# A change to a kernel

A Trainium2 kernel in raw Bass. Each change is traced through the code before it is run; then its result is given, and at the end why.

## The kernel

This version passes the check below. Parts that the changes do not touch are left out, as marked.

~~~python
from contextlib import ExitStack
import concourse.bass as bass
from concourse import mybir
F32 = mybir.dt.float32
F32R = mybir.dt.float32r
BF16 = mybir.dt.bfloat16
U32 = mybir.dt.uint32
I32 = mybir.dt.int32
ALU = mybir.AluOpType
ACT = mybir.ActivationFunctionType
AX = mybir.AxisListType
P = 128
EPS = 1e-5
ROUTER_TEMP = 1.5
MASKED = -1e30
PAIRS = 8
TOP = 2
BLOCKS = 2
ROWS = BLOCKS * P
WBUFS = 4
YBUFS = 4
FIN = 4
NO_TOKEN = 1e6
def postln_block(nc, x, wq, wk, wv, bq, bk, bv, wo, bo, gamma, beta, router_wt, w1, w2, out):
    SEQS, S, D = x.shape
    TILES = S // P
    HD = wq.shape[1]
    HEADS = 2 * PAIRS
    DH = HD // HEADS
    E = router_wt.shape[1]
    HID = w1.shape[1] // E
    CH = HID // P
    assert (S, D, DH, E, CH, TILES) == (256, P, 64, PAIRS, 4, 2)
    QUADS = PAIRS // 2
    LAST = SEQS * QUADS
    SCALE = DH ** -0.5
    TOKENS = SEQS * S
    CAP = TOKENS + ROWS
    TAIL = ROWS + 3 * S
    LINE = D + 5
    TOK, SLOT, GATE, MORE, KEEP = D, D + 1, D + 2, D + 3, D + 4
    NJ = (TOP * TOKENS + E * (ROWS - 1)) // ROWS
    COUNTED = SEQS - 3
    NJ1 = -(-(TOP * COUNTED * S - E * (ROWS - 1)) // ROWS)
    STEPS_PER_EXPERT = -(-TOKENS // ROWS)
    FINS = TOKENS // P // FIN
    queue = nc.dram_tensor("queue", (E * CAP + ROWS, LINE), F32, kind="Internal").ap()
    y_tok = nc.dram_tensor("y_tok", (TOP * TOKENS, D), F32, kind="Internal").ap()
    with ExitStack() as ctx:
        def sb(name, shape, dt=F32):
            return ctx.enter_context(nc.sbuf_tensor(name, shape, dt))
        def psum(name, shape):
            return ctx.enter_context(nc.psum_tensor(name, shape, F32))
        def sem(name):
            return ctx.enter_context(nc.semaphore(name))
        f_y = sb("f_y", [P, FINS, TOP, FIN * D])
        early_use = f_y[:].rearrange("p f k d -> p (f k d)")
        wqkv_raw = early_use[:, 0:3 * HD].rearrange("p (i c) -> p i c", i=3)
        ot = early_use[:, 3 * HD:3 * HD + 2 * PAIRS * S].rearrange("p (a c t) -> p a c t", a=2, c=PAIRS)
        v = early_use[:, 7 * HD:7 * HD + TILES * HD].rearrange("p (k c) -> p k c", k=TILES)
        wqkv_hi = sb("wqkv_hi", [P, 3, HD], F32R)
        wqkv_lo = sb("wqkv_lo", [P, 3, HD], F32R)
# ... lines 63 to 138 left out
        t_past = sb("t_past", [P, NJ1, E])
        t_expert = sb("t_expert", [P, NJ])
# ... lines 141 to 165 left out
        ps_s = psum("ps_s", [P, 2, 2, 512])
        ps_a = psum("ps_a", [P, 2, 512])
        ps_b = psum("ps_b", [P, 512])
        ps_f = psum("ps_f", [P, 512])
        x_loaded = [sem("x_loaded_even"), sem("x_loaded_odd")]
        attn_w_loaded = [sem("attn_w_loaded_first"), sem("attn_w_loaded_second")]
        small_loaded = sem("small_loaded")
        wo_loaded = sem("wo_loaded")
        spare_zeroed = sem("spare_zeroed")
# ... lines 175 to 178 left out
        attn_w_hi = sem("attn_w_hi")
        attn_w_lo = sem("attn_w_lo")
# ... lines 181 to 195 left out
        pt_first_done = sem("pt_first_done")
        v_done = sem("v_done")
        xt_hi_done = sem("xt_hi_done")
        xnt_done = sem("xnt_done")
# ... lines 200 to 203 left out
        probs_done = sem("probs_done")
        res_done = sem("res_done")
        xt_lo_done = sem("xt_lo_done")
# ... lines 207 to 257 left out
        def expert_out(j, i):
            return (ps_b if j % 2 == 0 else ps_a[:, 1])[:, i * P:(i + 1) * P]
        def logits_at(n):
            if n < SEQS:
                return ps_s[:, 1, 0, 384:384 + TILES * E]
            return ps_a[:, 1, 0:TILES * E] if n == SEQS else ps_f[:, 256:256 + TILES * E]
        def ranks_at(n):
            return ps_s[:, 1, 0, 384:384 + (TILES + 1) * E] if n < SEQS else ps_f[:, 384:384 + (TILES + 1) * E]
        def projection_at(n, i):
            return ps_f[:, 0:D] if n < SEQS else ps_f[:, i * D:(i + 1) * D]
        def sequences(step):
            for n in range(SEQS):
                for q in range(QUADS):
                    step(n, q, n * QUADS + q)
        MID = range(1, SEQS)
        LATE = range(2, SEQS)
        @block.sync
        def _(sp):
            for n in range(2):
                sp.dma_start(x_raw[:, n], x[n].rearrange("(i p) d -> p i d", p=P)).then_inc(x_loaded[n], 16)
            for half in range(2):
                cols = slice(half * 512, (half + 1) * 512)
                for i, w in enumerate((wq, wk, wv)):
                    sp.dma_start(wqkv_raw[:, i, cols], w[:, cols]).then_inc(attn_w_loaded[half], 16)
            sp.dma_start(wo_sb[:], wo.rearrange("p (c d) -> p c d", c=PAIRS)).then_inc(wo_loaded, 16)
            sp.wait_ge(consts_ready, 1)
            sp.dma_start(queue[E * CAP:E * CAP + ROWS].rearrange("(i p) d -> p i d", p=P),
                         empty[:, 0:BLOCKS]).then_inc(spare_zeroed, 16)
            def step(n, q, d):
                if q == 0 and 1 <= n < SEQS - 1:
                    sp.wait_ge(xt_ready, n)
                    sp.wait_ge(xb_done, n)
                    sp.dma_start(x_raw[:, (n + 1) % 2], x[n + 1].rearrange("(i p) d -> p i d", p=P)
                                 ).then_inc(x_loaded[(n + 1) % 2], 16)
                if q == 3 and n == SEQS - 2:
                    sp.wait_ge(tail_done, 1)
                    for e in range(E):
                        tail = sp.value_load(t_tail[0:1, e:e + 1], min_val=0, max_val=E * CAP - TAIL)
                        sp.dma_start(queue[bass.ds(tail, TAIL), :].rearrange("(p i) d -> p (i d)", p=P),
                                     empty[:].rearrange("p i d -> p (i d)")).then_inc(tails_zeroed, 16)
            sequences(step)
            def load_weights(j):
                buf = j % WBUFS
                if j >= WBUFS:
                    sp.wait_ge(m_rows_ready, j - WBUFS + 1)
                col = sp.value_load(tab_w[0:1, j:j + 1], min_val=0, max_val=(E - 1) * HID)
                sp.dma_start(m_w1[:, buf, :], w1[:, bass.ds(col, HID)]).then_inc(m_w_loaded[buf], 16)
                sp.dma_start(m_w2[:, buf, :], w2[:, bass.ds(col, HID)]).then_inc(m_w_loaded[buf], 16)
# ... lines 306 to 342 left out
        def _(pool):
# ... lines 344 to 381 left out
            LINKS = 8
# ... lines 383 to 420 left out
            def residual_input(n):
                pool.wait_ge(bo_done, 1)
                if n >= 1:
                    pool.wait_ge(res_done, n * TILES)
                pool.wait_ge(x_loaded[n % 2], (n // 2 + 1) * 16)
                for i in range(TILES):
                    ins = pool.tensor_tensor(xb[:, i, :], x_raw[:, n % 2, i, :], bo_sb[:], ALU.add)
                ins.then_inc(xb_done, 1)
            def step(n, q, d):
                if q == 3 and n in MID:
                    norm(n)
                if q == 3 and n < SEQS:
                    residual_input(n)
                if q == 3 and n in LATE:
                    send_tokens(n)
# ... lines 436 to 458 left out
        def _(act):
# ... lines 460 to 462 left out
            def evacuate_qk(d, pair):
                c = d % QUADS * 2 + pair
                act.wait_ge(qk_ready, d * 2 + pair + 1)
                act.activation(qk[:, pair, 0, :], ps_a[:, pair, 0:S], ACT.Identity, bias=bq_sb[:, c:c + 1])
                act.activation(qk[:, pair, 1, :], ps_a[:, pair, S:2 * S], ACT.Identity, bias=bk_sb[:, c:c + 1]
                               ).then_inc(qk_done, 1)
            def evacuate_second_v(count, half):
                act.wait_ge(v_ready, count)
                act.activation(v[:, 1, half * 512:(half + 1) * 512], ps_f[:], ACT.Copy).then_inc(v_done, 1)
            def exponentials(d, pair, h):
                row = probs[:, d % 2, pair, h, :]
                act.wait_ge(max_done, d * 4 + pair * 2 + h + 1)
                act.activation(row[:, 0:2 * P], row[:, 0:2 * P], ACT.Exp, scale=-1.0,
                               bias=neg_max[:, pair, h, 0:1], accum_out=sums[:, d % 2, pair, h, 0:1])
                act.activation(row[:, 2 * P:3 * P], row[:, 2 * P:3 * P], ACT.Exp, scale=-1.0,
                               bias=neg_max[:, pair, h, 1:2], accum_out=sums[:, d % 2, pair, h, 1:2]
                               ).then_inc(exp_done, 1)
            act.wait_ge(xt_ready, 1)
            act.activation(xt_hi[:, 0, :], ps_f[:, 0:S], ACT.Copy).then_inc(xt_hi_done, 1)
            act.wait_ge(small_loaded, 16 * 7)
            act.wait_ge(biases_ready, 1)
            evacuate_qk(0, 0)
            evacuate_qk(0, 1)
            def router_exponentials(n):
                act.wait_ge(r_diff_done, n - 1)
                act.activation(r_exp[:], r_diff[:], ACT.Exp, scale=1.0 / ROUTER_TEMP).then_inc(r_exp_done, 1)
            def copy_outputs(d):
                par, first = (d - 2) // QUADS % 2, (d - 2) % QUADS * 2
                act.wait_ge(o_ready, d - 1)
                act.activation(ot[:, par, first:first + 2, :].rearrange("p c t -> p (c t)"), ps_b[:], ACT.Copy
                               ).then_inc(ot_done, 1)
            def first_pt(d):
                act.wait_ge(pt_first_ready, d)
                act.activation(pt[:, 0], ps_s[:, 0, :, 0:3 * P], ACT.Copy).then_inc(pt_first_done, 1)
            def step(n, q, d):
                if q == 1 and n in LATE:
                    router_exponentials(n)
                if d < LAST:
                    for h in range(2):
                        exponentials(d, 0, h)
                if 2 <= d < LAST + 2:
                    copy_outputs(d)
                if q == 2 and n + 1 < SEQS:
                    act.wait_ge(xt_ready, n + 2)
                    act.activation(xt_hi[:, (n + 1) % 2, :], ps_f[:, 0:S], ACT.Copy).then_inc(xt_hi_done, 1)
                if d < LAST:
                    for h in range(2):
                        exponentials(d, 1, h)
                if d + 1 < LAST:
                    evacuate_qk(d + 1, 0)
                if q == 3 and n in MID:
                    act.wait_ge(zt_ready, n)
                if 1 <= d <= LAST:
                    first_pt(d)
                if q == 3 and n in MID:
                    act.activation(xnt[:].rearrange("p (i t) -> p i t", i=TILES), ps_s[:, 0, :, 3 * P:4 * P],
                                   ACT.Identity, scale=gamma_sb[:, 0:1], bias=beta_sb[:, 0:1]).then_inc(xnt_done, 1)
                if d + 1 < LAST:
                    evacuate_qk(d + 1, 1)
                if q == 0 and n < SEQS:
                    evacuate_second_v(n * 4 + 2, 0)
                if q == 3 and n < SEQS:
                    evacuate_second_v(n * 4 + 4, 1)
            sequences(step)
            def affine(j):
                act.wait_ge(m_xt_ready, j + 1)
                act.activation(m_xnt[:, j % 2, :], ps_a[:, 0, 0:ROWS], ACT.Identity, scale=gamma_sb[:, 0:1],
                               bias=beta_sb[:, 0:1]).then_inc(m_xnt_done, 1)
# ... lines 531 to 535 left out
            for j in range(NJ):
                for c in range(CH):
                    act.wait_ge(m_z_ready, j * CH + c + 1)
                    if j >= 1:
                        act.wait_ge(m_h_done, (j - 1) * CH + c + 1)
                    act.activation(m_tanh[:, c, :], ps_s[:, c // 2, c % 2, 0:ROWS], ACT.Tanh, scale=0.5
                                   ).then_inc(m_tanh_done, 1)
                if j + 1 < NJ:
                    affine(j + 1)
                if j == 2:
                    act.wait_ge(zt_ready, SEQS)
                    act.activation(xnt[:], ps_f[:, 0:S], ACT.Identity, scale=gamma_sb[:, 0:1],
                                   bias=beta_sb[:, 0:1]).then_inc(xnt_done, 1)
                if j == 4:
                    router_exponentials(SEQS + 1)
# ... lines 551 to 556 left out
                ins.then_inc(f_out_done, 1)
        @block.vector
        def _(dve):
            def split_attn_weights(half):
                cols = slice(half * 512, (half + 1) * 512)
                dve.wait_ge(attn_w_loaded[half], 16 * 3)
                dve.tensor_scalar(wqkv_hi[:, 0, cols], wqkv_raw[:, 0, cols], SCALE, None, ALU.mult)
                dve.tensor_copy(wqkv_hi[:, 1:3, cols], wqkv_raw[:, 1:3, cols]).then_inc(attn_w_hi, 1)
                dve.wait_ge(attn_w_hi, half + 1)
                dve.scalar_tensor_tensor(out=wqkv_lo[:, 0, cols], in0=wqkv_raw[:, 0, cols], scalar=SCALE,
                                         in1=wqkv_hi[:, 0, cols].bitcast(F32), op0=ALU.mult,
                                         op1=ALU.subtract)
                dve.tensor_tensor(wqkv_lo[:, 1:3, cols], wqkv_raw[:, 1:3, cols],
                                  wqkv_hi[:, 1:3, cols].bitcast(F32), ALU.subtract).then_inc(attn_w_lo, 1)
            def rest_of_xt(count, par):
                dve.wait_ge(xt_hi_done, count)
                dve.tensor_tensor(xt_lo[:, par, :], ps_f[:, 0:S], xt_hi[:, par, :].bitcast(F32), ALU.subtract
                                  ).then_inc(xt_lo_done, 1)
            split_attn_weights(0)
            rest_of_xt(1, 0)
            dve.wait_ge(small_loaded, 16 * 7)
            dve.tensor_scalar(bq_sb[:], bq_raw[:], SCALE, None, ALU.mult).then_inc(biases_ready, 1)
            dve.tensor_copy(bv_wide[:], bv_sb[:].unsqueeze(2).to_broadcast([P, PAIRS, P])).then_inc(bv_wide_done, 1)
            links = 0
            def link(ins):
                nonlocal links
                ins.then_inc(t_link, 1)
                links += 1
                dve.wait_ge(t_link, links)
            def cumulate(steps):
                link(dve.tensor_tensor(t_cumpart[:], steps.unsqueeze(1).to_broadcast([P, E, E]), upto[:], ALU.mult))
                link(dve.tensor_reduce(t_cum[:], t_cumpart[:], AX.X, ALU.add))
            def find_experts(first, last):
                n = last - first
                link(dve.tensor_tensor(t_past[:, 0:n], t_cum[:].unsqueeze(1).to_broadcast([P, n, E]),
                                       step_no[:, 0:n].unsqueeze(2).to_broadcast([P, n, E]), ALU.is_le))
                link(dve.tensor_reduce(t_expert[:, first:last], t_past[:, 0:n], AX.X, ALU.add))
            def find_offsets(first, last):
                n = last - first
                link(dve.tensor_tensor(t_part[:, 0:n], t_past[:, 0:n], t_jump[:].unsqueeze(1).to_broadcast([P, n, E]),
                                       ALU.mult))
                link(dve.tensor_reduce(t_offset[:, first:last], t_part[:, 0:n], AX.X, ALU.add))
            def first_table(part):
                if part == 0:
                    link(dve.tensor_tensor(t_used[:], t_count[:].unsqueeze(2).to_broadcast([P, E, STEPS_PER_EXPERT]),
                                           step_rows[:].unsqueeze(1).to_broadcast([P, E, STEPS_PER_EXPERT]), ALU.is_ge))
                    link(dve.tensor_reduce(t_steps[:], t_used[:], AX.X, ALU.add))
                    cumulate(t_steps[:])
                if part == 1:
                    link(dve.tensor_scalar(t_jump[:], t_steps[:], -float(ROWS), float(CAP), ALU.mult, ALU.add))
                    find_experts(0, NJ1)
                if part == 2:
                    find_offsets(0, NJ1)
                    link(dve.scalar_tensor_tensor(out=t_row[:, 0:NJ1], in0=step_no[:, 0:NJ1], scalar=float(ROWS),
                                                  in1=t_offset[:, 0:NJ1], op0=ALU.mult, op1=ALU.add))
                if part == 3:
                    dve.tensor_scalar(tab_w[:, 0:NJ1], t_expert[0:1, 0:NJ1], float(E - 1), float(HID), ALU.min, ALU.mult)
                    dve.tensor_scalar(tab_x[:, 0:NJ1], t_row[0:1, 0:NJ1], float(E * CAP), None, ALU.min
                                      ).then_inc(first_table_done, 1)
            def second_table(part):
# ... lines 617 to 628 left out
                if part == 3:
                    link(dve.tensor_tensor(t_skip[:], t_steps[:], t_taken[:, 1:E + 1], ALU.subtract))
                    link(dve.tensor_scalar(t_jump[:], t_skip[:], -float(ROWS), float(CAP), ALU.mult, ALU.add))
                    find_experts(NJ1, NJ)
                if part == 4:
                    find_offsets(NJ1, NJ)
                    link(dve.tensor_scalar(t_line[:, NJ1:NJ], step_no[:, 0:NJ - NJ1], t_taken[:, 0:1], float(ROWS),
# ... lines 636 to 642 left out
            def masked_maximum(d, pair, h):
                row = probs[:, d % 2, pair, h, :]
                dve.tensor_tensor_reduce(out=row[:, 0:2 * P], in0=ps_s[:, pair, h, 0:2 * P],
                                         in1=mask[:].rearrange("p a b -> p (a b)"), scale=-1.0,
                                         scalar=-MASKED, op0=ALU.add, op1=ALU.min,
                                         accum_out=neg_max[:, pair, h, 0:1])
                dve.tensor_tensor_reduce(out=row[:, 2 * P:3 * P], in0=ps_s[:, pair, h, 2 * P:3 * P],
                                         in1=mask[:, 1, :], scale=-1.0, scalar=-MASKED, op0=ALU.add,
                                         op1=ALU.min, accum_out=neg_max[:, pair, h, 1:2]).then_inc(max_done, 1)
            def normalise(d, pair):
                dve.wait_ge(exp_done, d * 4 + pair * 2 + 2)
                dve.reciprocal(inv_sums[:, d % 2, pair], sums[:, d % 2, pair]).then_inc(inv_done, 1)
                dve.wait_ge(inv_done, d * 2 + pair + 1)
                for h in range(2):
                    row = probs[:, d % 2, pair, h, :]
                    dve.tensor_scalar(row[:, 0:2 * P], row[:, 0:2 * P], inv_sums[:, d % 2, pair, h, 0:1], None, ALU.mult)
                    ins = dve.tensor_scalar(row[:, 2 * P:3 * P], row[:, 2 * P:3 * P],
                                            inv_sums[:, d % 2, pair, h, 1:2], None, ALU.mult)
                ins.then_inc(probs_done, 1)
            def evacuate_first_v(count, half):
                dve.wait_ge(v_ready, count)
                dve.tensor_copy(v[:, 0, half * 512:(half + 1) * 512], ps_f[:]).then_inc(v_done, 1)
# ... lines 665 to 691 left out
            def variance(n, q):
                if q == 2:
                    dve.wait_ge(res_done, n * TILES - 1)
                    dve.bn_stats(stats[:, 0, :], res[:, 0, :])
                if q == 3:
                    dve.wait_ge(res_done, n * TILES)
                    dve.bn_stats(stats[:, 1, :], res[:, 1, :]).then_inc(stats_done, 1)
                    dve.wait_ge(stats_done, n)
                    if n >= 2:
                        dve.wait_ge(z_done, n - 1)
                    for i in range(TILES):
                        ins = dve.bn_aggr(mv[:, i, :], stats[:, i, :])
                    ins.then_inc(mv_done, 1)
            def slots(n, q):
                if q == 3:
# ... lines 707 to 711 left out
                    dve.wait_ge(slot_part_done, n - 1)
                    dve.tensor_reduce(slot_f[:], slot_part[:], AX.X, ALU.add).then_inc(slot_f_done, 1)
                    dve.wait_ge(slot_f_done, n - 1)
                    if n >= 4:
# ... lines 716 to 722 left out
                                      ).then_inc(slots_done, 1)
                    if n == SEQS - 2:
                        dve.tensor_copy(t_tail[:], next_slot[0:1, (n + 1) % 2, :]).then_inc(tail_done, 1)
                        link(dve.scalar_tensor_tensor(out=t_count[:], in0=next_slot[:, (n + 1) % 2, :], scalar=-float(ROWS),
                                                      in1=expert_base[:], op0=ALU.add, op1=ALU.subtract))
            def router_difference(n):
                dve.wait_ge(logits_ready, n - 1)
                logits = logits_at(n).rearrange("p (i e) -> p i e", i=TILES)
                dve.tensor_reduce(r_negmax[:], logits, AX.X, ALU.max, negate=True).then_inc(r_negmax_done, 1)
                dve.wait_ge(r_negmax_done, n - 1)
                dve.tensor_tensor(r_diff[:], logits, r_negmax[:].unsqueeze(2).to_broadcast([P, TILES, E]),
                                  ALU.add).then_inc(r_diff_done, 1)
            def places(n):
                dve.wait_ge(ranks_ready, n - 1)
                if n >= 3:
                    dve.wait_ge(ranks_done, n - 2)
                dve.tensor_tensor(slot_if[:], ranks_at(n)[:, 0:TILES * E].rearrange("p (i e) -> p i e", i=TILES),
                                  next_slot[:, n % 2, :].unsqueeze(1).to_broadcast([P, TILES, E]), ALU.add)
                dve.tensor_tensor(next_slot[:, (n + 1) % 2, :], ranks_at(n)[:, TILES * E:(TILES + 1) * E],
                                  next_slot[:, n % 2, :], ALU.add).then_inc(ranks_done, 1)
            def second_pt(d):
                dve.wait_ge(pt_second_ready, d)
                dve.tensor_copy(pt[:, 1], ps_s[:, 1, :, 0:3 * P]).then_inc(pt_second_done, 1)
            def residual(n, i):
                dve.wait_ge(proj_ready, (n - 1) * TILES + (i + 1 if n < SEQS else TILES))
                if i == 0:
                    dve.wait_ge(xb_done, n)
                    if n >= 2:
                        dve.wait_ge(z_done, n - 1)
                dve.tensor_tensor(res[:, i, :], projection_at(n, i), xb[:, i, :], ALU.add).then_inc(res_done, 1)
            def step(n, q, d):
                if n in MID:
                    variance(n, q)
                if n == SEQS - 1 and q == 3:
                    first_table(3)
                if d < LAST:
                    dve.wait_ge(scores_ready, d * 2 + 1)
                    masked_maximum(d, 0, 0)
                    masked_maximum(d, 0, 1)
                    dve.wait_ge(scores_ready, d * 2 + 2)
                    masked_maximum(d, 1, 0)
                    masked_maximum(d, 1, 1)
                    normalise(d, 0)
                if n in LATE:
                    router(n, q)
                    slots(n, q)
                if n == 0 and q == 1:
                    dve.wait_ge(bo_ready, 1)
                    dve.tensor_tensor(bo_sb[:], ps_f[:, 0:D], bo_sb[:], ALU.add).then_inc(bo_done, 1)
                if q == 2 and n + 1 < SEQS:
                    rest_of_xt(n + 2, (n + 1) % 2)
                if q == 0 and n < SEQS:
                    evacuate_first_v(n * 4 + 1, 0)
                if q == 3 and n < SEQS:
                    evacuate_first_v(n * 4 + 3, 1)
                if d < LAST:
                    normalise(d, 1)
                if d >= 1:
                    second_pt(d)
                if n == SEQS - 1 and q < 3:
                    first_table(q)
                if q == 0 and n in LATE:
                    router_difference(n)
                if q == 2 and n in LATE:
                    places(n)
                if q in (1, 2) and n in MID:
                    residual(n, q - 1)
                if d == 0:
                    split_attn_weights(1)
            sequences(step)
            def destinations(j):
                dve.wait_ge(m_x_loaded[j % WBUFS], (j // WBUFS + 1) * 16)
                line = m_x[:, j % WBUFS]
                dve.scalar_tensor_tensor(out=m_second[:, j % 2, :], in0=line[:, :, SLOT], scalar=t_row[:, j:j + 1],
                                         in1=row_no[:], op0=ALU.subtract, op1=ALU.is_equal
                                         ).then_inc(m_second_done, 1)
                dve.wait_ge(m_second_done, j + 1)
                if j >= 2 * YBUFS:
                    dve.wait_ge(m_y_sent[j % YBUFS], (j // YBUFS - 1) * BLOCKS * 16)
                dve.scalar_tensor_tensor(out=m_dest[:, j % (2 * YBUFS), :], in0=m_second[:, j % 2, :], scalar=float(TOKENS),
                                         in1=line[:, :, TOK], op0=ALU.mult, op1=ALU.add).then_inc(m_dest_done, 1)
                if j >= 2:
                    dve.wait_ge(m_keep_done, j - 1)
                dve.scalar_tensor_tensor(out=m_scale[:, j % 2, :], in0=m_second[:, j % 2, :], scalar=1.0,
                                         in1=line[:, :, KEEP], op0=ALU.subtract, op1=ALU.mult
                                         ).then_inc(m_scale_done, 1)
                dve.tensor_tensor(m_extra[:, j % 2, :], m_second[:, j % 2, :], line[:, :, MORE], ALU.mult
                                  ).then_inc(m_extra_done, 1)
                dve.wait_ge(m_extra_done, j + 1)
                dve.tensor_tensor(m_gate[:, j % 4, :], m_extra[:, j % 2, :], line[:, :, GATE], ALU.add
                                  ).then_inc(m_gate_done, 1)
            def keep(j):
                dve.wait_ge(m_scale_done, j + 1)
                if j >= 3:
                    dve.wait_ge(m_rows_done, j - 2)
                for i in range(BLOCKS):
                    ins = dve.tensor_scalar(m_keep[:, j % 3, i, :], m_x[:, j % WBUFS, i, 0:D],
                                            m_scale[:, j % 2, i:i + 1], None, ALU.mult)
                ins.then_inc(m_keep_done, 1)
# ... lines 822 to 887 left out
        def _(pe):
            def product(dst, terms):
                for i, (lhs, rhs) in enumerate(terms):
                    ins = pe.matmul(dst, lhs, rhs, start=(i == 0), stop=(i == len(terms) - 1))
                return ins
            def split_terms(hi, lo, rhs_hi, rhs_lo):
                return [(hi, rhs_hi), (hi, rhs_lo), (lo, rhs_hi)]
            def qk_projection(par, c, pair):
                cols = slice(c * P, (c + 1) * P)
                for i in range(2):
                    ins = product(ps_a[:, pair, i * S:(i + 1) * S],
                                  split_terms(wqkv_hi[:, i, cols], wqkv_lo[:, i, cols],
                                              xt_hi[:, par, :], xt_lo[:, par, :]))
                ins.then_inc(qk_ready, 1)
            def v_projection(par, half, tile):
                toks, cols = slice(tile * P, (tile + 1) * P), slice(half * 512, (half + 1) * 512)
                product(ps_f[:], split_terms(xt_hi[:, par, toks], xt_lo[:, par, toks], wqkv_hi[:, 2, cols],
                                             wqkv_lo[:, 2, cols])).then_inc(v_ready, 1)
# ... lines 906 to 914 left out
            def attention_output(c, pair):
                for k, dst, src in ((0, slice(0, 2 * P), slice(0, 2 * P)), (1, slice(P, 2 * P), slice(2 * P, 3 * P))):
                    for h in range(2):
                        r = slice(h * DH, (h + 1) * DH)
                        cols = slice(pair * S + dst.start, pair * S + dst.stop)
                        ins = pe.matmul(ps_b[r, cols], v[:, k, c * P + h * DH:c * P + (h + 1) * DH], pt[:, pair, h, src],
                                        start=(k == 0), stop=(k == 1), skip_group_check=True)
                return ins
            def transpose_probs(buf, pair):
                for h in range(2):
                    for dst, src in ((0, 2 * P), (P, 0), (2 * P, P)):
                        ins = pe.transpose(ps_s[:, pair, h, dst:dst + P], probs[:, buf, pair, h, src:src + P], ident[:])
                return ins
            def router_logits(n):
                for i in range(TILES):
                    ins = pe.matmul(logits_at(n)[:, i * E:(i + 1) * E], xnt[:, i * P:(i + 1) * P],
                                    rw_sb[:], start=True, stop=True)
                ins.then_inc(logits_ready, 1)
# ... lines 933 to 940 left out
            def output_projection(n, i):
                par = (n - 1) % 2
                product(projection_at(n, i), [(ot[:, par, c, i * P:(i + 1) * P], wo_sb[:, c, :]) for c in range(PAIRS)]
                        ).then_inc(proj_ready, 1)
            def transpose_input(n):
                for i in range(TILES):
                    ins = pe.transpose(ps_f[:, i * P:(i + 1) * P], x_raw[:, n % 2, i, :], ident[:])
                ins.then_inc(xt_ready, 1)
            def first_filler(n, q):
                if q == 0 and n < SEQS:
                    if n == 0:
                        pe.wait_ge(xt_lo_done, 1)
                    else:
                        pe.wait_ge(v_done, n * 4)
                    v_projection(n % 2, 0, 0)
                if q == 1 and n == 0:
                    pe.wait_ge(v_done, 2)
                    pe.wait_ge(wo_loaded, 16)
                    pe.wait_ge(bv_wide_done, 1)
                    product(ps_f[:, 0:D], [(bv_wide[:, c, :], wo_sb[:, c, :]) for c in range(PAIRS)]).then_inc(bo_ready, 1)
                if q == 2 and n + 1 < SEQS:
                    if n == 0:
                        pe.wait_ge(bo_done, 1)
                    else:
                        pe.wait_ge(res_done, n * TILES - 1)
                    pe.wait_ge(x_loaded[(n + 1) % 2], ((n + 1) // 2 + 1) * 16)
                    transpose_input(n + 1)
                if q == 3 and n < SEQS:
                    if n == 0:
                        pe.wait_ge(xt_lo_done, 2)
                    else:
                        pe.wait_ge(res_done, n * TILES)
                    v_projection(n % 2, 1, 0)
            def second_filler(n, q):
                if q == 0 and n < SEQS:
                    pe.wait_ge(v_done, n * 4 + 1)
                    v_projection(n % 2, 0, 1)
                if q == 1 and n in MID:
                    pe.wait_ge(v_done, min(n * 4 + 2, SEQS * 4))
                    pe.wait_ge(ot_done, n * QUADS)
                    output_projection(n, 0)
                if q == 2 and n in MID:
                    if n + 1 < SEQS:
                        pe.wait_ge(xt_lo_done, n + 2)
                    else:
                        pe.wait_ge(res_done, n * TILES - 1)
                    output_projection(n, 1)
                if q == 3 and n < SEQS:
                    pe.wait_ge(v_done, n * 4 + 3)
                    v_projection(n % 2, 1, 1)
            def step(n, q, d):
                if d < LAST:
                    for pair in range(2):
                        pe.wait_ge(qk_done, d * 2 + pair + 1)
                        if d >= 2:
                            pe.wait_ge((pt_first_done, pt_second_done)[pair], d - 1)
                        if pair == 0 and q == 0 and n >= 2:
                            pe.wait_ge(xnt_done, n - 1)
                        if pair == 1 and q == 1 and n in LATE:
                            pe.wait_ge(r_diff_done, n - 1)
                        if pair == 1 and q == 3 and n in LATE:
                            pe.wait_ge(ranks_done, n - 1)
                        scores(pair)
                if 2 <= d < LAST + 2:
                    pe.wait_ge(pt_first_done, d - 1)
                    pe.wait_ge(pt_second_done, d - 1)
                    if q == 2:
                        pe.wait_ge(v_done, n * 4 + 2)
                    if q == 0:
                        pe.wait_ge(v_done, n * 4)
                    if d >= 3:
                        pe.wait_ge(ot_done, d - 2)
                    for pair in range(2):
                        ins = attention_output((d - 2) % QUADS * 2 + pair, pair)
                    ins.then_inc(o_ready, 1)
                first_filler(n, q)
                if d + 1 < LAST:
                    if q == 3:
                        pe.wait_ge(xt_lo_done, n + 2)
                    if d == 1:
                        pe.wait_ge(attn_w_lo, 2)
                    for pair in range(2):
                        qk_projection((d + 1) // QUADS % 2, (d + 1) % QUADS * 2 + pair, pair)
                if 1 <= d <= LAST:
                    pe.wait_ge(probs_done, d * 2 - 1)
                    pe.wait_ge(max_done, min(d * 4 + 2, LAST * 4))
                    transpose_probs((d - 1) % 2, 0).then_inc(pt_first_ready, 1)
                if q == 3 and n in MID:
                    pe.wait_ge(z_done, n)
                    for i in range(TILES):
                        ins = pe.transpose(ps_s[:, 0, i, 3 * P:4 * P], z[:, (n - 1) % 2, i, 0:D], ident[:])
                    ins.then_inc(zt_ready, 1)
                if 1 <= d <= LAST:
                    pe.wait_ge(max_done, min(d * 4 + 4, LAST * 4))
                if q == 0 and n in LATE:
                    pe.wait_ge(xnt_done, n - 1)
                    router_logits(n)
                if q == 2 and n in LATE:
                    pe.wait_ge(r_diff_done, n - 1)
                    pe.wait_ge(chosen_any_done, n - 1)
                    ranks(n)
                if 1 <= d <= LAST:
                    pe.wait_ge(probs_done, d * 2)
                    transpose_probs((d - 1) % 2, 1).then_inc(pt_second_ready, 1)
                second_filler(n, q)
            pe.wait_ge(consts_ready, 1)
            pe.wait_ge(x_loaded[0], 16)
            transpose_input(0)
            pe.wait_ge(attn_w_lo, 1)
            pe.wait_ge(xt_lo_done, 1)
            qk_projection(0, 0, 0)
            qk_projection(0, 1, 1)
            sequences(step)
            def transpose_x(j):
                pe.wait_ge(m_x_loaded[j % WBUFS], (j // WBUFS + 1) * 16)
                if j >= 1:
                    pe.wait_ge(m_xnt_done, j)
                for i in range(BLOCKS):
                    ins = pe.transpose(ps_a[:, 0, i * P:(i + 1) * P], m_x[:, j % WBUFS, i, 0:D], ident[:])
                ins.then_inc(m_xt_ready, 1)
            def hidden(j):
                pe.wait_ge(m_w_loaded[j % WBUFS], (j // WBUFS + 1) * 32)
                pe.wait_ge(m_xnt_done, j + 1)
                for c in range(CH):
                    if j >= 1:
                        pe.wait_ge(m_h_done, (j - 1) * CH + c + 1)
                    pe.matmul(ps_s[:, c // 2, c % 2, 0:ROWS], m_w1[:, j % WBUFS, c * P:(c + 1) * P], m_xnt[:, j % 2, :],
                              start=True, stop=True).then_inc(m_z_ready, 1)
            def output(j):
                if j >= 2:
                    pe.wait_ge(m_rows_done, j - 1)
                for c in range(CH):
                    pe.wait_ge(m_h_done, j * CH + c + 1)
                    for i in range(BLOCKS):
                        ins = pe.matmul(expert_out(j, i), m_h[:, j % 2, c, i * P:(i + 1) * P],
# ... lines 1076 to 1079 left out
            def step_outputs(d):
                pe.wait_ge(pt_first_done, d - 1)
                pe.wait_ge(pt_second_done, d - 1)
                pe.wait_ge(ot_done, d - 2)
                for pair in range(2):
                    ins = attention_output((d - 2) % QUADS * 2 + pair, pair)
                ins.then_inc(o_ready, 1)
            pe.wait_ge(v_done, SEQS * 4)
            step_outputs(LAST)
            transpose_x(0)
            pe.wait_ge(max_done, LAST * 4)
            pe.wait_ge(probs_done, LAST * 2 - 1)
            transpose_probs((LAST - 1) % 2, 0).then_inc(pt_first_ready, 1)
            pe.wait_ge(xnt_done, SEQS - 1)
            router_logits(SEQS)
            pe.wait_ge(probs_done, LAST * 2)
            transpose_probs((LAST - 1) % 2, 1).then_inc(pt_second_ready, 1)
            step_outputs(LAST + 1)
            for j in range(NJ):
                hidden(j)
                if j == 0:
                    pe.wait_ge(ot_done, LAST)
                    for i in range(TILES):
                        output_projection(SEQS, i)
                if j + 1 < NJ:
                    transpose_x(j + 1)
                if j == 1:
                    pe.wait_ge(r_diff_done, SEQS - 1)
                    pe.wait_ge(chosen_any_done, SEQS - 1)
                    pe.wait_ge(res_done, SEQS * TILES)
                    ranks(SEQS)
                if j == 2:
# ... lines 1112 to 1116 left out
                if j == 3:
                    pe.wait_ge(xnt_done, SEQS)
                    router_logits(SEQS + 1)
                if j == 6:
# ... lines 1121 to 1126 left out
def kernel(L0_attn_x, L0_attn_Wq, L0_attn_Wk, L0_attn_Wv, L0_attn_bq, L0_attn_bk, L0_attn_bv, L0_attn_Wo,
# ... lines 1128 to 1131 left out
    def columns(a, n):
        a = np.asarray(a)
        return a.reshape(n, P, -1).transpose(1, 0, 2).reshape(P, -1)
    def by_input(w):
        w = np.asarray(w)
        return w.transpose(1, 0, 2).reshape(P, -1)
    ins = {
        "x": L0_attn_x,
        "wq": by_input(L0_attn_Wq), "wk": by_input(L0_attn_Wk), "wv": by_input(L0_attn_Wv),
        "bq": columns(L0_attn_bq, PAIRS), "bk": columns(L0_attn_bk, PAIRS), "bv": columns(L0_attn_bv, PAIRS),
        "wo": columns(L0_attn_Wo, PAIRS),
        "bo": np.broadcast_to(np.asarray(L0_attn_bo), (P, P)),
# ... lines 1144 to 1150 left out
    for name, a in ins.items():
        a = np.ascontiguousarray(a)
        arrays["in_" + name] = a
        args.append(nc.dram_tensor("in_" + name, a.shape, mybir.dt.from_np(a.dtype), kind="ExternalInput").ap())
    shape = arrays["in_x"].shape
    out = nc.dram_tensor("out_x", shape, F32, kind="ExternalOutput").ap()
# ... lines 1157 to 1160 left out
~~~

## The check

Each version is built for the chip and then run in the instruction-level simulator with its race detector on. The run must end, and the outputs must be finite and agree with the reference within bounds. A version can fail by a data race, a semaphore race, a deadlock, NaN or inf, wrong values, a read of memory that it has not written, or a refusal by the build. The simulator fills memory that was never written with NaN and refuses most reads of bytes that still belong to an earlier tile. The race detector takes semaphore waits and drains, with what follows from them, as order. Queue order serves between TensorE's matmuls and transposes, except in the row-tile case below; on another engine it does not order a compute instruction's write after an earlier compute instruction's read, whatever the distance. It also counts as data races, when nothing orders them, two engines on one PSUM bank and 32-partition quadrant, reads included; two matmuls from different row tiles of one tiling mode into one bank and quadrant; and two Pool instructions in which different Q7 cores both read or both write the same 16 partitions, the cores being counted from each operand's start partition. A wait on an engine's compute instruction covers its earlier compute instructions. Most reads of SBUF or PSUM bytes last written under another tensor's name are refused, padding included.

## Change 1, to the kernel above

~~~diff
--- before.py
+++ after.py
@@ -40,7 +40,7 @@
     LINE = D + 5
     TOK, SLOT, GATE, MORE, KEEP = D, D + 1, D + 2, D + 3, D + 4
     NJ = (TOP * TOKENS + E * (ROWS - 1)) // ROWS
-    COUNTED = SEQS - 3
+    COUNTED = SEQS - 4
     NJ1 = -(-(TOP * COUNTED * S - E * (ROWS - 1)) // ROWS)
     STEPS_PER_EXPERT = -(-TOKENS // ROWS)
     FINS = TOKENS // P // FIN
@@ -168,7 +168,7 @@
         ps_b = psum("ps_b", [P, 512])
         ps_f = psum("ps_f", [P, 512])
         x_loaded = [sem("x_loaded_even"), sem("x_loaded_odd")]
-        attn_w_loaded = [sem("attn_w_loaded_first"), sem("attn_w_loaded_second")]
+        attn_w_loaded = [sem("attn_w_loaded_%d" % i) for i in range(6)]
         small_loaded = sem("small_loaded")
         wo_loaded = sem("wo_loaded")
         spare_zeroed = sem("spare_zeroed")
@@ -273,12 +273,14 @@
         LATE = range(2, SEQS)
         @block.sync
         def _(sp):
-            for n in range(2):
+            def load_x(n):
                 sp.dma_start(x_raw[:, n], x[n].rearrange("(i p) d -> p i d", p=P)).then_inc(x_loaded[n], 16)
+            load_x(0)
             for half in range(2):
                 cols = slice(half * 512, (half + 1) * 512)
                 for i, w in enumerate((wq, wk, wv)):
-                    sp.dma_start(wqkv_raw[:, i, cols], w[:, cols]).then_inc(attn_w_loaded[half], 16)
+                    sp.dma_start(wqkv_raw[:, i, cols], w[:, cols]).then_inc(attn_w_loaded[half * 3 + i], 16)
+            load_x(1)
             sp.dma_start(wo_sb[:], wo.rearrange("p (c d) -> p c d", c=PAIRS)).then_inc(wo_loaded, 16)
             sp.wait_ge(consts_ready, 1)
             sp.dma_start(queue[E * CAP:E * CAP + ROWS].rearrange("(i p) d -> p i d", p=P),
@@ -479,6 +481,12 @@
                                ).then_inc(exp_done, 1)
             act.wait_ge(xt_ready, 1)
             act.activation(xt_hi[:, 0, :], ps_f[:, 0:S], ACT.Copy).then_inc(xt_hi_done, 1)
+            for half in range(2):
+                cols = slice(half * 512, (half + 1) * 512)
+                for i in range(3):
+                    act.wait_ge(attn_w_loaded[half * 3 + i], 16)
+                    act.activation(wqkv_hi[:, i, cols], wqkv_raw[:, i, cols], ACT.Copy, scale=SCALE if i == 0 else 1.0
+                                   ).then_inc(attn_w_hi, 1)
             act.wait_ge(small_loaded, 16 * 7)
             act.wait_ge(biases_ready, 1)
             evacuate_qk(0, 0)
@@ -505,6 +513,8 @@
                 if q == 2 and n + 1 < SEQS:
                     act.wait_ge(xt_ready, n + 2)
                     act.activation(xt_hi[:, (n + 1) % 2, :], ps_f[:, 0:S], ACT.Copy).then_inc(xt_hi_done, 1)
+                if q == 2 and n == SEQS - 1:
+                    evacuate_second_v(n * 4 + 4, 1)
                 if d < LAST:
                     for h in range(2):
                         exponentials(d, 1, h)
@@ -521,7 +531,7 @@
                     evacuate_qk(d + 1, 1)
                 if q == 0 and n < SEQS:
                     evacuate_second_v(n * 4 + 2, 0)
-                if q == 3 and n < SEQS:
+                if q == 3 and n < SEQS - 1:
                     evacuate_second_v(n * 4 + 4, 1)
             sequences(step)
             def affine(j):
@@ -557,25 +567,28 @@
                 ins.then_inc(f_out_done, 1)
         @block.vector
         def _(dve):
-            def split_attn_weights(half):
+            def rest_of_weights(half, i):
                 cols = slice(half * 512, (half + 1) * 512)
-                dve.wait_ge(attn_w_loaded[half], 16 * 3)
-                dve.tensor_scalar(wqkv_hi[:, 0, cols], wqkv_raw[:, 0, cols], SCALE, None, ALU.mult)
-                dve.tensor_copy(wqkv_hi[:, 1:3, cols], wqkv_raw[:, 1:3, cols]).then_inc(attn_w_hi, 1)
-                dve.wait_ge(attn_w_hi, half + 1)
-                dve.scalar_tensor_tensor(out=wqkv_lo[:, 0, cols], in0=wqkv_raw[:, 0, cols], scalar=SCALE,
-                                         in1=wqkv_hi[:, 0, cols].bitcast(F32), op0=ALU.mult,
-                                         op1=ALU.subtract)
-                dve.tensor_tensor(wqkv_lo[:, 1:3, cols], wqkv_raw[:, 1:3, cols],
-                                  wqkv_hi[:, 1:3, cols].bitcast(F32), ALU.subtract).then_inc(attn_w_lo, 1)
+                dve.wait_ge(attn_w_hi, half * 3 + i + 1)
+                if i == 0:
+                    ins = dve.scalar_tensor_tensor(out=wqkv_lo[:, 0, cols], in0=wqkv_raw[:, 0, cols], scalar=SCALE,
+                                                   in1=wqkv_hi[:, 0, cols].bitcast(F32), op0=ALU.mult, op1=ALU.subtract)
+                else:
+                    ins = dve.tensor_tensor(wqkv_lo[:, i, cols], wqkv_raw[:, i, cols], wqkv_hi[:, i, cols].bitcast(F32),
+                                            ALU.subtract)
+                ins.then_inc(attn_w_lo, 1)
             def rest_of_xt(count, par):
                 dve.wait_ge(xt_hi_done, count)
                 dve.tensor_tensor(xt_lo[:, par, :], ps_f[:, 0:S], xt_hi[:, par, :].bitcast(F32), ALU.subtract
                                   ).then_inc(xt_lo_done, 1)
-            split_attn_weights(0)
             rest_of_xt(1, 0)
+            rest_of_weights(0, 0)
+            rest_of_weights(0, 1)
             dve.wait_ge(small_loaded, 16 * 7)
             dve.tensor_scalar(bq_sb[:], bq_raw[:], SCALE, None, ALU.mult).then_inc(biases_ready, 1)
+            rest_of_weights(0, 2)
+            for i in range(3):
+                rest_of_weights(1, i)
             dve.tensor_copy(bv_wide[:], bv_sb[:].unsqueeze(2).to_broadcast([P, PAIRS, P])).then_inc(bv_wide_done, 1)
             links = 0
             def link(ins):
@@ -586,11 +599,12 @@
             def cumulate(steps):
                 link(dve.tensor_tensor(t_cumpart[:], steps.unsqueeze(1).to_broadcast([P, E, E]), upto[:], ALU.mult))
                 link(dve.tensor_reduce(t_cum[:], t_cumpart[:], AX.X, ALU.add))
-            def find_experts(first, last):
+            def past_experts(first, last):
                 n = last - first
                 link(dve.tensor_tensor(t_past[:, 0:n], t_cum[:].unsqueeze(1).to_broadcast([P, n, E]),
                                        step_no[:, 0:n].unsqueeze(2).to_broadcast([P, n, E]), ALU.is_le))
-                link(dve.tensor_reduce(t_expert[:, first:last], t_past[:, 0:n], AX.X, ALU.add))
+            def count_experts(first, last):
+                link(dve.tensor_reduce(t_expert[:, first:last], t_past[:, 0:last - first], AX.X, ALU.add))
             def find_offsets(first, last):
                 n = last - first
                 link(dve.tensor_tensor(t_part[:, 0:n], t_past[:, 0:n], t_jump[:].unsqueeze(1).to_broadcast([P, n, E]),
@@ -600,16 +614,20 @@
                 if part == 0:
                     link(dve.tensor_tensor(t_used[:], t_count[:].unsqueeze(2).to_broadcast([P, E, STEPS_PER_EXPERT]),
                                            step_rows[:].unsqueeze(1).to_broadcast([P, E, STEPS_PER_EXPERT]), ALU.is_ge))
+                if part == 1:
                     link(dve.tensor_reduce(t_steps[:], t_used[:], AX.X, ALU.add))
+                if part == 2:
                     cumulate(t_steps[:])
-                if part == 1:
                     link(dve.tensor_scalar(t_jump[:], t_steps[:], -float(ROWS), float(CAP), ALU.mult, ALU.add))
-                    find_experts(0, NJ1)
-                if part == 2:
+                if part == 4:
+                    past_experts(0, NJ1)
+                if part == 5:
+                    count_experts(0, NJ1)
+                if part == 6:
                     find_offsets(0, NJ1)
                     link(dve.scalar_tensor_tensor(out=t_row[:, 0:NJ1], in0=step_no[:, 0:NJ1], scalar=float(ROWS),
                                                   in1=t_offset[:, 0:NJ1], op0=ALU.mult, op1=ALU.add))
-                if part == 3:
+                if part == 7:
                     dve.tensor_scalar(tab_w[:, 0:NJ1], t_expert[0:1, 0:NJ1], float(E - 1), float(HID), ALU.min, ALU.mult)
                     dve.tensor_scalar(tab_x[:, 0:NJ1], t_row[0:1, 0:NJ1], float(E * CAP), None, ALU.min
                                       ).then_inc(first_table_done, 1)
@@ -629,7 +647,8 @@
                 if part == 3:
                     link(dve.tensor_tensor(t_skip[:], t_steps[:], t_taken[:, 1:E + 1], ALU.subtract))
                     link(dve.tensor_scalar(t_jump[:], t_skip[:], -float(ROWS), float(CAP), ALU.mult, ALU.add))
-                    find_experts(NJ1, NJ)
+                    past_experts(NJ1, NJ)
+                    count_experts(NJ1, NJ)
                 if part == 4:
                     find_offsets(NJ1, NJ)
                     link(dve.tensor_scalar(t_line[:, NJ1:NJ], step_no[:, 0:NJ - NJ1], t_taken[:, 0:1], float(ROWS),
@@ -723,6 +742,7 @@
                                       ).then_inc(slots_done, 1)
                     if n == SEQS - 2:
                         dve.tensor_copy(t_tail[:], next_slot[0:1, (n + 1) % 2, :]).then_inc(tail_done, 1)
+                    if n == SEQS - 3:
                         link(dve.scalar_tensor_tensor(out=t_count[:], in0=next_slot[:, (n + 1) % 2, :], scalar=-float(ROWS),
                                                       in1=expert_base[:], op0=ALU.add, op1=ALU.subtract))
             def router_difference(n):
@@ -754,7 +774,7 @@
                 if n in MID:
                     variance(n, q)
                 if n == SEQS - 1 and q == 3:
-                    first_table(3)
+                    first_table(7)
                 if d < LAST:
                     dve.wait_ge(scores_ready, d * 2 + 1)
                     masked_maximum(d, 0, 0)
@@ -773,22 +793,20 @@
                     rest_of_xt(n + 2, (n + 1) % 2)
                 if q == 0 and n < SEQS:
                     evacuate_first_v(n * 4 + 1, 0)
-                if q == 3 and n < SEQS:
+                if q == (3 if n < SEQS - 1 else 1):
                     evacuate_first_v(n * 4 + 3, 1)
                 if d < LAST:
                     normalise(d, 1)
                 if d >= 1:
                     second_pt(d)
-                if n == SEQS - 1 and q < 3:
-                    first_table(q)
+                if SEQS - 2 <= n and d < LAST - 1:
+                    first_table(d - (SEQS - 2) * QUADS)
                 if q == 0 and n in LATE:
                     router_difference(n)
                 if q == 2 and n in LATE:
                     places(n)
                 if q in (1, 2) and n in MID:
                     residual(n, q - 1)
-                if d == 0:
-                    split_attn_weights(1)
             sequences(step)
             def destinations(j):
                 dve.wait_ge(m_x_loaded[j % WBUFS], (j // WBUFS + 1) * 16)
@@ -949,7 +967,7 @@
             def first_filler(n, q):
                 if q == 0 and n < SEQS:
                     if n == 0:
-                        pe.wait_ge(xt_lo_done, 1)
+                        pe.wait_ge(attn_w_lo, 3)
                     else:
                         pe.wait_ge(v_done, n * 4)
                     v_projection(n % 2, 0, 0)
@@ -965,8 +983,15 @@
                         pe.wait_ge(res_done, n * TILES - 1)
                     pe.wait_ge(x_loaded[(n + 1) % 2], ((n + 1) // 2 + 1) * 16)
                     transpose_input(n + 1)
-                if q == 3 and n < SEQS:
+                if q == 1 and n == SEQS - 1:
+                    pe.wait_ge(v_done, n * 4 + 2)
+                    v_projection(n % 2, 1, 0)
+                if q == 2 and n == SEQS - 1:
+                    pe.wait_ge(res_done, n * TILES - 1)
+                    v_projection(n % 2, 1, 1)
+                if q == 3 and n < SEQS - 1:
                     if n == 0:
+                        pe.wait_ge(attn_w_lo, 6)
                         pe.wait_ge(xt_lo_done, 2)
                     else:
                         pe.wait_ge(res_done, n * TILES)
@@ -976,16 +1001,16 @@
                     pe.wait_ge(v_done, n * 4 + 1)
                     v_projection(n % 2, 0, 1)
                 if q == 1 and n in MID:
-                    pe.wait_ge(v_done, min(n * 4 + 2, SEQS * 4))
+                    pe.wait_ge(v_done, n * 4 + (2 if n < SEQS - 1 else 3))
                     pe.wait_ge(ot_done, n * QUADS)
                     output_projection(n, 0)
                 if q == 2 and n in MID:
                     if n + 1 < SEQS:
                         pe.wait_ge(xt_lo_done, n + 2)
                     else:
-                        pe.wait_ge(res_done, n * TILES - 1)
+                        pe.wait_ge(v_done, n * 4 + 4)
                     output_projection(n, 1)
-                if q == 3 and n < SEQS:
+                if q == 3 and n < SEQS - 1:
                     pe.wait_ge(v_done, n * 4 + 3)
                     v_projection(n % 2, 1, 1)
             def step(n, q, d):
@@ -1018,7 +1043,7 @@
                     if q == 3:
                         pe.wait_ge(xt_lo_done, n + 2)
                     if d == 1:
-                        pe.wait_ge(attn_w_lo, 2)
+                        pe.wait_ge(attn_w_lo, 5)
                     for pair in range(2):
                         qk_projection((d + 1) // QUADS % 2, (d + 1) % QUADS * 2 + pair, pair)
                 if 1 <= d <= LAST:
@@ -1046,8 +1071,8 @@
             pe.wait_ge(consts_ready, 1)
             pe.wait_ge(x_loaded[0], 16)
             transpose_input(0)
-            pe.wait_ge(attn_w_lo, 1)
             pe.wait_ge(xt_lo_done, 1)
+            pe.wait_ge(attn_w_lo, 2)
             qk_projection(0, 0, 0)
             qk_projection(0, 1, 1)
             sequences(step)
@@ -1058,10 +1083,10 @@
                 for i in range(BLOCKS):
                     ins = pe.transpose(ps_a[:, 0, i * P:(i + 1) * P], m_x[:, j % WBUFS, i, 0:D], ident[:])
                 ins.then_inc(m_xt_ready, 1)
-            def hidden(j):
+            def hidden(j, chunks=range(CH)):
                 pe.wait_ge(m_w_loaded[j % WBUFS], (j // WBUFS + 1) * 32)
                 pe.wait_ge(m_xnt_done, j + 1)
-                for c in range(CH):
+                for c in chunks:
                     if j >= 1:
                         pe.wait_ge(m_h_done, (j - 1) * CH + c + 1)
                     pe.matmul(ps_s[:, c // 2, c % 2, 0:ROWS], m_w1[:, j % WBUFS, c * P:(c + 1) * P], m_xnt[:, j % 2, :],
@@ -1089,19 +1114,24 @@
             transpose_x(0)
             pe.wait_ge(max_done, LAST * 4)
             pe.wait_ge(probs_done, LAST * 2 - 1)
+            pe.wait_ge(xnt_done, SEQS - 1)
             transpose_probs((LAST - 1) % 2, 0).then_inc(pt_first_ready, 1)
-            pe.wait_ge(xnt_done, SEQS - 1)
             router_logits(SEQS)
             pe.wait_ge(probs_done, LAST * 2)
             transpose_probs((LAST - 1) % 2, 1).then_inc(pt_second_ready, 1)
+            pe.wait_ge(pt_first_done, LAST)
+            hidden(0, range(0, 2))
             step_outputs(LAST + 1)
+            hidden(0, range(2, CH))
             for j in range(NJ):
-                hidden(j)
+                if j >= 1:
+                    hidden(j)
                 if j == 0:
+                    transpose_x(1)
                     pe.wait_ge(ot_done, LAST)
                     for i in range(TILES):
                         output_projection(SEQS, i)
-                if j + 1 < NJ:
+                if 1 <= j < NJ - 1:
                     transpose_x(j + 1)
                 if j == 1:
                     pe.wait_ge(r_diff_done, SEQS - 1)
~~~

### Trace

1. Hunks in order.
- `COUNTED = SEQS - 4` shrinks `NJ1`; `t_past` is `[P, NJ1, E]`.
- `attn_w_loaded` becomes six semaphores, one per weight DMA; `load_x(1)` moves behind them.
- ACT gains six copies `wqkv_raw` → `wqkv_hi` (F32R), each `attn_w_hi` +1.
- ACT's last `evacuate_second_v(n*4+4, 1)` moves to q=2 for n=SEQS-1.
- DVE `rest_of_weights` writes `wqkv_lo`, `attn_w_lo` counts to 6; `split_attn_weights` goes.
- `find_experts` splits in two; `first_table` spreads over parts 0..7; `t_count` is written at n=SEQS-3.
- DVE's last `evacuate_first_v(n*4+3, 1)` moves to q=1.
- PE: new `attn_w_lo` counts; the last sequence's half-1 `v_projection` moves to q=1 and q=2 (`ps_f`).
- PE tail: `hidden(0)` split by chunks (`ps_s`), `transpose_x(1)` moved up (`ps_a[:, 0]`).

2. Size of `t_past`. `second_table` part 3 writes `t_past[:, 0:NJ-NJ1]`; does it fit in NJ1 rows? With S=256, ROWS=256, E=8: NJ = (512·SEQS+2040)//256 = 2·SEQS+7. NJ1 = ceil((512·COUNTED−2040)/256) = 2·COUNTED−7. Before: NJ1 = 2·SEQS−13, NJ−NJ1 = 20, needing SEQS ≥ 17. After: NJ1 = 2·SEQS−15, NJ−NJ1 = 22, needing SEQS ≥ 19. The passing code gives SEQS ≥ 17; only 17 or 18 would break. SEQS and the shape of `t_part` are not printed, so this stays open as a small risk.

3. Weight semaphores. Each `attn_w_loaded[k]` has one DMA and one wait for 16. ACT increments `attn_w_hi` in order (0,q),(0,k),(0,v),(1,q),(1,k),(1,v) = 1..6; DVE waits `half*3+i+1`, which also carries the DMA order for its `wqkv_raw` read. `attn_w_lo` follows the same order. PE: `qk_projection(0,0..1)` needs half-0 q,k: wait 2. `v_projection` half 0: wait 3. At d=1 `qk_projection` uses c=4,5, columns 512 up: wait 5. Half-1 v at n=0,q=3: wait 6. The dropped `xt_lo_done ≥ 1` in `first_filler` is still in the PE prologue. Cycle? ACT's copies wait only on DMAs; `biases_ready` comes after `rest_of_weights(0,1)`, which needs `attn_w_hi ≥ 2`, issued before ACT waits on `biases_ready`. No cycle. ACT already writes `xt_hi`, which is read through `.bitcast(F32)` like `wqkv_hi`; whether a scaled Copy into F32R is legal the Trainium skill does not say.

4. Aliasing in `f_y`. HD=1024: `wqkv_raw` is 0:3072, `ot` 3072:7168, `v` 7168:9216. Disjoint, so the longer raw reads meet no `ot` or `v` write.

5. `ps_f` in the last sequence, N=SEQS−1. Order of PE writes and the waits:
- q=0: v(0,0), v(0,1): `v_ready` 4N+1, 4N+2, as before.
- q=1 first filler: waits `v_done ≥ 4N+2` (ACT finished reading), writes v(1,0), `v_ready` 4N+3. DVE evacuates at q=1, `v_done` 4N+3.
- q=1 second filler: waits `v_done ≥ 4N+3`, `output_projection(N,0)`; DVE `residual(N,0)` gives `res_done` 2N−1.
- q=2 first filler: waits `res_done ≥ 2N−1`, writes v(1,1), `v_ready` 4N+4; ACT evacuates at q=2.
- q=2 second filler: waits `v_done ≥ 4N+4`, `output_projection(N,1)`.
Each write waits for the prior reader. `v_done` has two incrementers, but each increment depends on a `v_ready` that PE issues only after waiting the previous count (directly, or through `res_done` after the 4N+3 wait), so counts are unambiguous. `res_done ≥ 2N` is no longer waited at q=3; the next `ps_f` write, `output_projection(SEQS, i)`, follows `z_done ≥ N` at q=3, downstream of `variance`'s `res_done ≥ n*TILES` via `norm` (left out).

6. Overwrite of `v` half 1 (columns 512:1024). Its readers from sequence N−1 are `attention_output` with (d−2)%4 = 2,3, issued at q=0 and q=1 of N, before `first_filler` on PE. DVE's write waits `v_ready ≥ 4N+3`, incremented by a later matmul; the Trainium skill, "TensorE: Matmul & The Clock Gate", states matmuls finish in program order. Closed. New readers at d=LAST wait `v_done ≥ SEQS*4`.

7. Deadlock at q=1 and q=2. DVE at q=1 waits `v_ready` 4N+3 after `normalise(d,0)`. PE reaches that filler needing `qk_done`, `pt_*_done ≥ d−1`, `ot_done ≥ d−2`, `v_done` 4N+2, all produced in earlier steps. ACT at q=2 waits `v_ready` 4N+4 before `exponentials(d,1)`; PE needs `res_done` 2N−1, the end of DVE's q=1 step, which needs `proj_ready`, which needs `ot_done ≥ 4N`: `copy_outputs(4N+1)` yields count 4N at ACT's q=1. DVE's `normalise(d,1)` at q=2 waits on ACT, and nothing before PE's filler waits on it. No cycle.

8. Tables. `t_count` is written at n=SEQS−3, q=3 and linked. `d − (SEQS−2)·4` runs 0..6 for d < LAST−1; part 7 runs at the last q=3. Part 3 is empty. Part 2 reads `t_steps` (linked in part 1); parts 4, 5, 6 each read linked results. `next_slot[(n+1)%2]` is written by `places(n)` at q=2, whose call at n covers sequence n−2: sequences 0..SEQS−5, that is SEQS−4 = COUNTED. Ordering of the new read after `places`' write: the read sits after `slot_f_done ≥ n−1`, a wait on a DVE instruction issued later than `places(n)`, which covers it. The next write of that parity, `places(n+2)`, follows the link wait. `tail_done` stays at SEQS−2, counting SEQS−3 sequences, matching `TAIL = ROWS + 3*S`. The waits that guard early row loads are left out; an earlier count only names rows sent earlier.

9. PE tail. `transpose_probs(.,0)` writes `ps_s[:,0]` banks that ACT's `xnt` read touches; `xnt_done ≥ SEQS−1` now precedes it. `hidden(0, 0:2)` writes `ps_s[:,0,h,0:256]` after `pt_first_done ≥ LAST`. ACT's tail before `affine(0)` is left out (531–535); `transpose_x(0)` is issued earlier, so `m_xnt_done ≥ 1` is reachable unless `affine(0)` stands behind `copy_outputs(LAST+1)`. That would need `o_ready` from `step_outputs(LAST+1)`, now behind `hidden(0, 0:2)`: a cycle if so ordered. The order is unprinted; the verdict cannot rest on it. `hidden(0, 2:4)` writes `ps_s[:,1]` after `step_outputs` waits `pt_second_done ≥ LAST`; `logits_at(SEQS)` is in `ps_a[:,1]`. ACT's tanh on chunks 0,1 reads banks `ps_s[:,0]`, while PE writes `ps_b` and `ps_s[:,1]`: different banks. `transpose_x(1)` waits `m_xnt_done ≥ 1`, so ACT has left `ps_a[:,0]`; `affine(1)` still waits `m_xt_ready ≥ 2`. Its wait on `m_x_loaded[1]` now precedes `output_projection(SEQS)`; step 1 rows come from the first table, counted from sequences long sent.

10. Weighing. No printed line leaves an access unordered or a wait unmet. The riskiest new printed access is DVE's early write of `v[:, 0, 512:1024]` at the last q=1, closed by `dve.wait_ge(v_ready, count)` behind the earlier `attention_output` matmuls, together with the `ps_f` chain closed by `pe.wait_ge(v_done, n * 4 + 4)`. Open risks rest on unprinted lines: ACT's tail order against `hidden(0, range(0, 2))` (deadlock), and the room in `t_past` and `t_part` for 22 steps; the scaled F32R Copy, on which the skill is silent, is open too. On the printed lines the version is expected to pass.

Verdict before the run: it passes the check (chance of passing: 62 in 100).

### Result

The version passed the check.

## Why change 1 passed

A near version failed with a data race:

~~~text
PsumBankConflict: PSUM bank conflict (core 0): PE WRITE(ps_s) and the earlier Activation READ(ps_s) both use PSUM bank 0, partitions 0-31, and nothing orders them: the earlier instruction is Activation instruction #1959 and engine PE is only synchronized with Activation instructions through #1958.
Prior Instruction I-7567 : ACT Activation out=[dt.float32@xnt_set:[[256, 128], [1, 256]]] in=[dt.float32@ps_s_set+384:[[2048, 128], [512, 2], [1, 128]], dt.float32@beta_sb_set:[[1, 128], [1, 1]], dt.float32@gamma_sb_set:[[1, 128], [1, 1]], 0] func=ActivationFunctionType.Identity  update:S[xnt_done]++1
[cut]
~~~

From that version to this one:

~~~diff
--- before.py
+++ after.py
@@ -1115,6 +1115,6 @@
             pe.wait_ge(max_done, LAST * 4)
             pe.wait_ge(probs_done, LAST * 2 - 1)
+            pe.wait_ge(xnt_done, SEQS - 1)
             transpose_probs((LAST - 1) % 2, 0).then_inc(pt_first_ready, 1)
-            pe.wait_ge(xnt_done, SEQS - 1)
             router_logits(SEQS)
             pe.wait_ge(probs_done, LAST * 2)
~~~

The tightest place is the PE tail. At the last q=3 step ACT runs `first_pt(d)` and then the `xnt` activation, which reads `ps_s[:, 0, :, 3 * P:4 * P]`. PE's next `transpose_probs((LAST - 1) % 2, 0)` writes columns 0:384 of the same two banks.

The message fits this pair: the prior instruction reads `ps_s_set+384` and increments `xnt_done`, and PE is synchronized only through #1958, one short of #1959. #1958 is likely `first_pt(LAST - 1)`, covered by `step_outputs(LAST)`. The PE side is cut from the message, but the writer is that transpose: it is the only PE work that the moved wait newly precedes.

The message names the shared bank, the partitions and the missing order. The Trainium skill, "PSUM — Partial Sum Buffer", states that two engines on one bank and quadrant collide even at disjoint columns. The two agree. `pe.wait_ge(xnt_done, SEQS - 1)` above the transpose closes it, since `MID` gives SEQS−1 increments.

The earlier kernel had the same late wait. There `pe.wait_ge(v_done, SEQS * 4)` was met by ACT's `evacuate_second_v(n * 4 + 4, 1)` at q=3, issued after the `xnt` read, so it covered that read. The change moves that evacuation to q=2, ahead of the read, and the cover goes. The pass is the simulator's; a chip run is not run.

The trace in hindsight. Step 9 decided it: "`xnt_done ≥ SEQS−1` now precedes it". It did not say why the move became necessary; step 5 traced the moved `v_done` increments without noting that `v_done ≥ SEQS*4` stopped covering ACT's `xnt` read. 

The pass settles three doubts for the simulator: the 22 steps of `past_experts(NJ1, NJ)` fit in `t_past` and `t_part` (step 2), the scaled F32R Copy builds (step 3), and `hidden(0, range(0, 2))` meets no cycle (step 9).

Steps 2, 5 (`norm`), 8 (`slots`, the waits that guard early row loads, and a guess that `places(n)` counts sequence n−2) and 9 (ACT's tail) rested on left-out lines.

To carry over. When an instruction that increments a semaphore moves earlier on its engine, list the instructions it now precedes and check whether a wait on it was their only cover. Check PSUM readers by bank and quadrant, not by column.
